# A change to a kernel

A Trainium2 kernel in raw Bass. Each change is traced through the code before it is run; then its result is given, and at the end why.

## The inputs

The reference program's inputs, by name, type and shape:

~~~text
x: float32 [6250, 512]
src: int32 [100000]
dst: int32 [100000]
L0_gnn_W_self1: float32 [512, 512]
L0_gnn_W_neigh1: float32 [512, 512]
L0_gnn_b1: float32 [512]
L0_gnn_W_self2: float32 [512, 512]
L0_gnn_W_neigh2: float32 [512, 512]
L0_gnn_b2: float32 [512]
L0_ffn_Wg: float32 [512, 8]
L0_ffn_W1: float32 [8, 512, 512]
L0_ffn_b1: float32 [8, 512]
L0_ffn_W2: float32 [8, 512, 512]
L0_ffn_b2: float32 [8, 512]
L0_ffn_gamma: float32 [8, 512]
L0_ffn_beta: float32 [8, 512]
~~~

## The kernel

This version passes the check below. Parts that the changes do not touch are left out, as marked.

~~~python
from contextlib import ExitStack
import numpy as np
import concourse.bass as bass
from concourse import mybir
F32 = mybir.dt.float32
F32R = mybir.dt.float32r
F16 = mybir.dt.float16
BF16 = mybir.dt.bfloat16
I32 = mybir.dt.int32
U32 = mybir.dt.uint32
ALU = mybir.AluOpType
ACT = mybir.ActivationFunctionType
AX = mybir.AxisListType
P = 128
N, D, E = 6250, 512, 100000
NE = 8
KC = D // P
NT = -(-N // P)
# ... lines 19 to 52 left out
LEAST = 2
YT = 2 * NT + LEAST * NE + 1
TQ = YT + 1
LQ = AHEAD + YT + TE
NB = NE * KC
NCH = NB // 2
SCAN0 = 4
SPLIT0 = SCAN0 + NCH + 4
assert SPLIT0 + NCH <= NT - 3
def start_of(g):
    return min(g * P, LAST)
def build(nc, x, src, dst, w_self1, w_neigh1, b1, w_self2, w_neigh2, b2, Wg, W1, eb1, W2, eb2, gamma, beta, out):
    xn_d = nc.dram_tensor("xn_scratch", (N, 2 * D), F16, kind="Internal").ap()
    h1_d = nc.dram_tensor("h1_scratch", (N, 2 * D), F16, kind="Internal").ap()
    xn2_d = nc.dram_tensor("xn2_scratch", (N, D), F32, kind="Internal").ap()
    gate_d = nc.dram_tensor("gate_scratch", (N, NE), F32, kind="Internal").ap()
    wsplit_d = nc.dram_tensor("expert_weights_scratch", (NCH, P, 2, 2, 2 * D), F16, kind="Internal").ap()
    wmax_d = nc.dram_tensor("weight_bounds_scratch", (P, 3), F32, kind="Internal").ap()
    with ExitStack() as ctx:
        def sem(name):
            return ctx.enter_context(nc.semaphore(name))
        def sbc(c, name, shape, dt=F32):
            return c.enter_context(nc.sbuf_tensor(name, shape, dt))
        def sb(name, shape, dt=F32):
            return sbc(ctx, name, shape, dt)
# ... lines 78 to 83 left out
        srcT = sb("srcT", [P, ETP], I32)
# ... lines 85 to 91 left out
        up_col = sb("up_col", [P, 2], F16)
# ... lines 93 to 96 left out
        bound_e = sb("bound_e", [P, 1], I32)
        inv2 = sb("inv2", [P, 1])
        sc2 = sb("sc2", [P, 1])
        sc2_e = sb("sc2_e", [P, 1], I32)
        re2 = sb("re2", [P, 1])
        rsel = sb("rsel", [2, 2])
        rseli = sb("rseli", [2, 2], I32)
        tab_tile = sb("tab_tile", [1, NT], I32)
# ... lines 105 to 111 stand in the diff
        idcode = sb("idcode", [P, NT])
        id_two = sb("id_two", [P, 2, 2], F32R)
        nobody = sb("nobody", [P, NT])
        tri = sb("tri", [P, NE, NE])
        lstq = sb("lstq", [P, LQ], I32)
        validq = sb("validq", [P, LQ])
        b1T = sb("b1T", [P, NE, KC])
# ... lines 119 to 124 left out
        wts_all = sb("wts", [P, 4, 2, KC, D], F32R)
        wts = [wts_all[:, 2 * i:2 * i + 2] for i in range(2)]
        wts_e = wts_all[:, 0:2].rearrange("p r h k n -> p r (h k n)").bitcast(F16).rearrange(
            "p r (c h m b n) -> p r c h m b n", c=2, h=2, m=2, b=2)
        store_all = sb("store_all", [P, 32, D])
        rows, w_raw = store_all[:, 0:SLOTS].bitcast(F16), store_all[:, 24:32].rearrange("p (m k) n -> p m k n", m=2)
        bias_all = sb("bias", [2, 2, D], F32R)
        bias = [bias_all[:, i, :] for i in range(2)]
        wg_s = sb("wg_s", [P, KC, NE])
# ... lines 134 to 136 left out
        with ExitStack() as c1:
            ln_in = [store_all[:, i * LN_ROWS:(i + 1) * LN_ROWS] for i in range(LN_IN)]
            ln_out = [store_all[:, LN_IN * LN_ROWS:(LN_IN + 1) * LN_ROWS].bitcast(F16) if i < 1 else
                      sbc(c1, f"ln_out{i}", [P, LN_ROWS, 2 * D], F16)[:] for i in range(LN_BUF)]
# ... lines 141 to 145 left out
            ed_i = sbc(c1, "ed_i", [EP, 2, EB, P], I32)
# ... lines 147 to 149 left out
            tid_i = sbc(c1, "tid_i", [EP, EB], I32)
            tid = sbc(c1, "tid", [EP, EB])
            thr_i = sbc(c1, "thr_i", [P, NT], I32)
# ... lines 153 to 155 left out
            iota_i = sbc(c1, "iota_i", [P, P], I32)
# ... lines 157 to 183 left out
            col_i = sbc(c1, "col_i", [P, COLS], I32)
            part_i = sbc(c1, "part_i", [P, 1], I32)
            part = sbc(c1, "part", [P, 1])
            ecol_i = sbc(c1, "ecol_i", [P, NE, NE], I32)
            erow_i = sbc(c1, "erow_i", [P, NE, NE], I32)
            ecol = sbc(c1, "ecol", [P, NE, NE])
            erow = sbc(c1, "erow", [P, NE, NE])
        with ExitStack() as c2:
            of_experts = sbc(c2, "of_experts", [P, 6 * 1024])
            sel = sbc(c2, "sel", [P, 2 * ST + 1, P], F16)
            sel_n = sbc(c2, "sel_n", [P, 2, P], F16)
            pair = of_experts[:, 0:D].bitcast(F16)
            agg_s = of_experts[:, 2 * D:3 * D]
            self_t = of_experts[:, D:2 * D].bitcast(F16)
            aT = sbc(c2, "aT", [P, 2, KC, P], F32R)
            sT = sbc(c2, "sT", [P, 2, KC, P], F32R)
# ... lines 200 to 203 left out
            w_halves = store_all[:, SLOTS:SLOTS + 4].rearrange("p a d -> p (a d)").bitcast(F16).rearrange(
# ... lines 205 to 207 left out
            scan_max = sbc(c2, "scan_max", [P, NCH, 2])
            scan_min = sbc(c2, "scan_min", [P, NCH, 2])
# ... lines 210 to 213 left out
            w_mask = sbc(c2, "w_mask", [P, 3], I32)
# ... lines 215 to 219 left out
            xT = w_raw[:, 1, 2].rearrange("p (k n) -> p k n", k=KC)
# ... lines 221 to 238 left out
            place_i = sbc(c2, "place_i", [P, 2], I32)
            row_i = sbc(c2, "row_i", [P, 2], I32)
            row_f = sbc(c2, "row_f", [P, 2])
            col_f = sbc(c2, "col_f", [P, 2])
            tq_i = sbc(c2, "tq_i", [1, TQ], I32)
            tq = sbc(c2, "tq", [1, TQ])
            ebase_i = sbc(c2, "ebase_i", [P, NE], I32)
            ebase = sbc(c2, "ebase", [P, NE])
        with ExitStack() as c3:
            m_x2, m_y2 = store_all[:, 13:15], store_all[:, 15:17]
            m_h, m_yb, m_n, m_ng = (store_all[:, i] for i in range(4))
# ... lines 250 to 256 stand in the diff
            m_r = sbc(c3, "m_r", [P, 1])
            m_rg = sbc(c3, "m_rg", [P, 1])
            m_b = sbc(c3, "m_b", [P, 1])
            m_g = sbc(c3, "m_g", [P, 2 * NE])
            m_gs = sbc(c3, "m_gs", [P, 1])
            idx_x = sbc(c3, "idx_x", [P, 2], I32)
            idx_g = sbc(c3, "idx_g", [P, 2], I32)
            idx_s = sbc(c3, "idx_s", [P, 2], I32)
            nrow = sbc(c3, "nrow", [P, NE])
            valid = sbc(c3, "valid", [P, NE, TE])
            ntile = sbc(c3, "ntile", [P, NE])
            t_tri = sbc(c3, "t_tri", [P, NE, NE])
            tcum = sbc(c3, "tcum", [P, NE])
            t_odd = sbc(c3, "t_odd", [1, 1], I32)
            t_cmp = sbc(c3, "t_cmp", [1, TQ, NE])
            t_e = sbc(c3, "t_e", [1, TQ])
            lst_d = sbc(c3, "lst_d", [P, NE, TE])
            lst_0 = sbc(c3, "lst_0", [P, NE])
            lall = sbc(c3, "lall", [P, NE, TE + 1])
            lst_v = sbc(c3, "lst_v", [P, NE, TE])
            lst = sbc(c3, "lst", [P, NE, TE], I32)
            gap, gexp, gsum, g0, g1 = (store_all[:, 18, i * NT:(i + 1) * NT] for i in range(5))
            gm, gm1 = (store_all[:, 19 + i, 0:NT * NE].rearrange("p (n e) -> p n e", e=NE) for i in range(2))
        ps = ctx.enter_context(nc.psum_tensor("ps", [P, 8, 512], F32))
# ... lines 281 to 289 left out
        mxT_p, mh_p, mhT_p, my_p = (ps[:, i, :] for i in range(4))
# ... lines 291 to 311 left out
        s_wraw = sem("s_wraw")
        s_wh = sem("s_wh")
        s_wl = sem("s_wl")
# ... lines 315 to 334 left out
        s_cnt = sem("s_cnt")
        M = {n: sem(f"m_{n}") for n in ("xT xHi xLo h hc hT hr hHi hLo y yb bst mv std r rg b norm gam out "
# ... lines 337 to 342 left out
        TAB_DONE = 36
        BOUNDED = 5
        SCALED = BOUNDED + 8
# ... lines 346 to 351 stand in the diff
        STORED = 16 * (NT + 1)
        CNT_DONE = 13
        ENDS = CNT_DONE - 3
        LISTED = 2 * NE + 2
        block = ctx.enter_context(nc.Block())
        def value(eng, cell, top):
            return eng.value_load(cell, min_val=0, max_val=top)
        def all_tiles(eng):
# ... lines 360 to 365 stand in the diff
                act.activation(wts[par][:, m, 0], w_raw[:, m], ACT.Copy).then_inc(s_whi, 1)
        def weights_lo(dve, n, par):
            for m in range(2):
                dve.wait_ge(s_whi, n * 2 + m + 1)
                dve.tensor_tensor(wts[par][:, m, 1], w_raw[:, m], wts[par][:, m, 0].bitcast(F32),
                                  ALU.subtract).then_inc(s_wlo, 1)
# ... lines 372 to 375 left out
        def all_xn(eng):
            for i in range(LN_BUF):
                eng.wait_ge(s_xn[i], 16 * (len(range(i, LN_CH, LN_BUF)) + (i == (LN_CH - 1) % LN_BUF)))
        def biases(dve):
# ... lines 380 to 386 left out
            dve.tensor_tensor(bias_all[:], bias_t[:], bias_raw[:], ALU.add).then_inc(s_bstep, 1)
# ... lines 388 to 391 left out
        def alone(eng, semaphore, v):
            eng.wait_ge(semaphore, v)
            eng.sem_inc(s_passed, 1)
        def within(v, top):
            return v if isinstance(v, int) else v.with_bounds(min_val=0, max_val=top)
        def layer(eng, l, hooks, step=None, ahead=0, opening=None, tail=None, loop_end=None, early=(), between={},
                  drain=None):
            head = HEAD[l]
            def cell(t, i):
                return t[0:1, i:i + 1] if isinstance(i, int) else t[0:1, bass.ds(i, 1)]
            def tiles_of(g):
                packed = value(eng, cell(tab_tile, g), ET * PACK + ET)
                return within(packed // PACK, ET), within(packed % PACK, ET)
            def tile(g, p, more={}, base=0):
                steps = step and not (isinstance(g, int) and g + ahead >= NT)
                if ahead:
                    e0, n = tiles_of(g)
                    with eng.If_lt(eng.to_reg(0), eng.to_reg(n)):
                        step(ST, g, p, value(eng, cell(tab_extra, g), NT * ET), within(e0 + ST, ETP - 1))
# ... lines 411 to 422 left out
                if ahead:
                    with eng.If_lt(eng.to_reg(0), eng.to_reg(n)):
                        x0 = value(eng, cell(tab_extra, g), NT * ET)
                        with eng.If_lt(eng.to_reg(1), eng.to_reg(n)):
                            with eng.Fori(1, n) as j:
                                step(ST, g, p, x0 + j, within(e0 + ST + j, ETP - 1))
                        loop_end(x0 + n)
                elif step:
                    with eng.If_lt(eng.to_reg(0), eng.to_reg(m)):
# ... lines 432 to 477 left out
        def _(sp):
# ... lines 479 to 561 left out
            sp.wait_ge(s_cnt, CNT_DONE)
# ... lines 563 to 573 left out
        def _(pool):
# ... lines 575 to 609 left out
            for l, rows_d in ((0, xn_d), (1, h1_d)):
# ... lines 611 to 615 left out
                for t in range(TT):
# ... lines 617 to 622 left out
                    pool.indirect_dma_start(
                        rows[:, t % SLOTS, :], None, rows_d,
                        bass.IndirectOffsetOnAxis(ap=srcT[:, t:t + 1], axis=0)).then_inc(s_rows[t % FLY], 16)
            def column(q):
                return lstq[:, q + AHEAD:q + AHEAD + 1] if isinstance(q, int) else lstq[:, bass.ds(q + AHEAD, 1)]
            def next_rows(q, half, landed):
                if landed is not None:
                    alone(pool, M["x"][half], landed)
                pool.tensor_copy(idx_x[:, half:half + 1], column(q)).then_inc(M["idx"], 1)
            def next_gates(q, half, landed):
                if landed is not None:
                    alone(pool, M["g"][half], landed)
                pool.tensor_copy(idx_g[:, half:half + 1], column(q)).then_inc(M["idxg"], 1)
            def next_places(q, half):
                pool.tensor_copy(idx_s[:, half:half + 1], column(q)).then_inc(M["idxs"], 1)
            def gather_x(q, half):
                if not (isinstance(q, int) and q < 2):
                    alone(pool, M["xT"], q - 1)
                alone(pool, M["idx"], q + 1)
                pool.indirect_dma_start(m_x2[:, half], None, xn2_d,
                                        bass.IndirectOffsetOnAxis(ap=idx_x[:, half:half + 1], axis=0)) \
                    .then_inc(M["x"][half], 16)
            def gather_gates(q, half):
                if not (isinstance(q, int) and q < 2):
                    alone(pool, M["gs"], q - 1)
                alone(pool, M["idxg"], q + 1)
                pool.indirect_dma_start(m_g[:, half * NE:(half + 1) * NE], None, gate_d,
                                        bass.IndirectOffsetOnAxis(ap=idx_g[:, half:half + 1], axis=0)) \
                    .then_inc(M["g"][half], 16)
            def scatter(q, half):
                if not (isinstance(q, int) and q == 0):
                    alone(pool, M["scat"], 16 * q)
                alone(pool, M["idxs"], q + 1)
                alone(pool, M["out"], q + 2)
                pool.indirect_dma_start(out, bass.IndirectOffsetOnAxis(ap=idx_s[:, half:half + 1], axis=0), m_y2[:, half], None,
# ... lines 658 to 670 stand in the diff
            next_rows(0, 0, None)
            gather_x(0, 0)
            next_rows(1, 1, None)
            gather_x(1, 1)
            pool.wait_ge(s_cnt, ENDS)
            places_of = [value(pool, tab_tiles[0:1, e:e + 1], YT - 1) + AHEAD for e in range(1, NE)]
            pool.wait_ge(s_lst, 3)
            for e, c in zip(range(1, NE), places_of):
                pool.wait_ge(s_lst, 2 * e + 1)
                pool.tensor_copy(lstq[:, bass.ds(c, TE)], lst[:, e, :]).then_inc(s_lst, 1)
                pool.wait_ge(s_lst, 2 * e + 2)
                pool.tensor_copy(validq[:, bass.ds(c, TE)], valid[:, e, :]).then_inc(s_lst, 1)
            own = pool.value_load(tab_end[0:1, 1:2], min_val=2 * NT, max_val=YT - 3)
            pool.wait_ge(s_lst, LISTED - 1)
            pool.tensor_copy(lstq[:, bass.ds(own + AHEAD, 1)], lstq[:, bass.ds(own + (AHEAD - 1), 1)]).then_inc(s_lst, 1)
            pool.wait_ge(s_lst, LISTED)
            next_rows(2, 0, 16)
            next_gates(0, 0, None)
            gather_x(2, 0)
            next_rows(3, 1, 16)
            pool.wait_ge(s_cnt, CNT_DONE)
            qT = all_tiles(pool)
            pool.wait_ge(s_gate_st, 48)
            for q in range(4):
                tile_m(q, q % 2, q // 2)
            with pool.Fori(2, within(qT // 2, YT // 2)) as q2:
# ... lines 697 to 702 stand in the diff
            alone(pool, M["scat"], 16 * (qe + 2))
            for half in range(2):
                alone(pool, M["x"][half], (qe + 6 - 2 * half) // 2 * 16)
        @block.scalar
        def _(act):
# ... lines 708 to 710 left out
            for j, lst in enumerate((src, dst)):
# ... lines 712 to 724 left out
            def ln_norm(c):
# ... lines 726 to 728 left out
                pn = slice(0, P if c < LN_CH - 1 else LN_LEFT)
# ... lines 730 to 744 left out
            for l in range(2):
                S = L[l]
                all_xn(act)
# ... lines 748 to 753 stand in the diff
                own, res_d, res = ((xn_d, h1_d, pair), (h1_d, out, x2_t))[l]
                act.dma_start(self_t[:], rows_at(own, 0)).then_inc(S["self"], 16)
                if l == 0:
# ... lines 757 to 760 left out
                def load_self(n, p):
                    if isinstance(n, int) and n >= NT:
                        return
                    alone(act, S["selfT"], n)
                    alone(act, S["self"], n * 16)
                    act.dma_start(self_t[:], rows_at(own, n)).then_inc(S["self"], 16)
                def load_x(n, p):
                    if not (isinstance(n, int) and n == 0):
                        alone(act, S["res"], n)
                        alone(act, S["xt"], n * 16)
                    act.dma_start(x_t, rows_at(x, n)).then_inc(S["xt"], 16)
                def store_res(n, p):
                    alone(act, S["res"], n + 1)
                    if not (isinstance(n, int) and n == 0):
                        alone(act, S["store"], n * 16)
                    for r in own_rows(n):
                        act.dma_start(rows_at(res_d, n)[r], res[r]).then_inc(S["store"], 16)
                def store_norm(n, p):
                    alone(act, S["xn2"], n + 1)
                    if not (isinstance(n, int) and n == 0):
                        alone(act, S["xst"], n * 16)
                    for r in own_rows(n):
                        act.dma_start(rows_at(xn2_d, n)[r], xn2_t[r]).then_inc(S["xst"], 16)
# ... lines 784 to 798 stand in the diff
                def load_bounds(c, p):
                    act.wait_ge(s_wmove, 16)
                    act.dma_start(of_experts[:, 3 * D:3 * D + 3 * P],
                                  wmax_d.rearrange("(a p) c -> a (p c)", a=1).to_broadcast([P, P * 3])).then_inc(s_wmove, 16)
                def store_split(c, p):
                    alone(act, s_wl, c + 3)
                    for h in range(2):
                        act.dma_start(wsplit_d[bass.ds(c, 1), :, h].rearrange("a p m n -> (a p) m n"),
                                      w_halves[:, h]).then_inc(s_wst, 16)
                def evac(g, p):
# ... lines 809 to 815 left out
                    act.activation(agg_s[:], agg_p[p], ACT.Identity,
                                   scale=by[:, g:g + 1] if isinstance(g, int) else
                                   by[:, bass.ds(g, 1)]).then_inc(S["evac"], 1)
# ... lines 819 to 826 left out
                def relu(n, p):
                    act.wait_ge(S["dense"], n + 1)
                    act.wait_ge(S["store"], n * 16)
                    act.activation(pair[:, 0:D], dense_p[l][p], ACT.Relu, scale=sc2[:, 0:1])
                    act.activation(h_t[:], dense_p[l][p], ACT.Relu, scale=sc2[:, 0:1]).then_inc(S["relu"], 1)
                def expert_hi(c, p):
                    alone(act, s_wraw, c * 32 + (NCH + 1) * 32)
# ... lines 834 to 869 left out
                if l == 0:
                    hooks[17] = [(relu, 1)]
                else:
# ... lines 873 to 880 stand in the diff
                act.wait_ge(M["h"], q)
                act.activation(m_xT[:, 0].rearrange("p k n -> p (k n)"), mxT_p, ACT.Identity, scale=UP).then_inc(M["xHi"], 1)
            def h_copy(q):
# ... lines 884 to 886 left out
            def h_relu(q, e):
                act.wait_ge(M["hT"], q + 1)
                act.wait_ge(M["hLo"], q)
                for k in range(KC):
                    bias = b1T[:, e, k:k + 1] if isinstance(e, int) else \
# ... lines 892 to 901 stand in the diff
                act.activation(m_std[:], m_mv[:, 1:2], ACT.Sqrt, bias=eps_col[:, 0:1],
                               scale=1.0).then_inc(M["std"], 1)
            def m_norm(q):
                act.wait_ge(M["b"], q + 1)
                act.wait_ge(M["gam"], q)
                act.activation(m_n, m_yb, ACT.Identity, bias=m_b[:, 0:1],
                               scale=m_rg[:, 0:1]).then_inc(M["norm"], 1)
            def expert_of_last(q):
                cell = tab_use[0:1, q:q + 1] if isinstance(q, int) else tab_use[0:1, bass.ds(q, 1)]
                return within(value(act, cell, (PACK + 1) * NE) % PACK, NE - 1)
            act.wait_ge(s_gate, 1)
# ... lines 913 to 940 stand in the diff
            def didv(ins, wait=False):
                kv[0] += 1
                ins.then_inc(s_constv, 1)
# ... lines 944 to 950 left out
            didv(dve.tensor_scalar(rsel[:, 1:2], rseli[:, 1:2], -2.0, 3.0, ALU.mult, ALU.add))
# ... lines 952 to 954 left out
            didv(dve.tensor_scalar(thr_hi[:], thr_lo[:], float(P), None, ALU.add))
# ... lines 956 to 966 left out
            didv(dve.tensor_scalar(idcode[:], thr[:], part[:, 0:1], -float(MID), ALU.add, ALU.add), wait=True)
# ... lines 968 to 980 left out
            def ln_stats(c):
                dve.wait_ge(s_ln_in[c % LN_IN], 16 * (c // LN_IN + 1 + (c == LN_CH - 1)))
                pn = slice(0, P if c < LN_CH - 1 else LN_LEFT)
# ... lines 984 to 1001 left out
            def ln_low(c):
                dve.wait_ge(s_ln_n, c + 1)
                pn = slice(0, P if c < LN_CH - 1 else LN_LEFT)
# ... lines 1005 to 1056 left out
            def tables2():
# ... lines 1058 to 1073 left out
                t(dve.scalar_tensor_tensor(out=tab_tile[:], in0=f_row[:], scalar=float(PACK), in1=n_row[:, 0:NT],
                                           op0=ALU.mult, op1=ALU.add), wait=False)
# ... lines 1076 to 1078 left out
                t(dve.tensor_tensor(ahead[:], tiles, over_b(b_first), ALU.subtract), wait=False)
                t(dve.scalar_tensor_tensor(out=base[:], in0=iota[0:EP, 0:NT], scalar=float(ST * PACK), in1=b_extra,
                                           op0=ALU.mult, op1=ALU.add))
                t(dve.tensor_scalar(in_win[:], ahead[:], 1.0, float(ST), ALU.add, ALU.min), wait=False)
                t(dve.tensor_scalar(in_more[:], ahead[:], float(1 - ST), 0.0, ALU.add, ALU.max))
                t(dve.tensor_tensor(in_more[:], in_more[:], over_b(b_more), ALU.min))
                t(dve.scalar_tensor_tensor(out=in_win[:], in0=in_win[:], scalar=float(PACK), in1=in_more[:],
                                           op0=ALU.mult, op1=ALU.add))
                t(dve.tensor_tensor(in_win[:], in_win[:], over_b(base[:]), ALU.add))
# ... lines 1088 to 1122 left out
            dve.sem_inc(s_wl, 2)
            dve.sem_inc(s_scan, 2)
            for l in range(2):
                S = L[l]
                all_xn(dve)
# ... lines 1128 to 1133 stand in the diff
                    dve.wait_ge(s_constv, CONSTV + 1)
                    dve.wait_ge(L[0]["rdeg"], NT)
                    dve.tensor_scalar(rdeg2[:], rdeg[:], re2[:, 0:1], None, ALU.mult).then_inc(s_rdeg2, 1)
                    dve.tensor_copy(run[:], ebase[:]).then_inc(s_constv, 1)
                    dve.wait_ge(s_constv, CONSTV + 3)
                def tile_iota(g, p):
                    dve.tensor_scalar(nodes_p[l][:, p, :], iota[:], start_col[:, g:g + 1] if isinstance(g, int) else
                                      start_col[:, bass.ds(g, 1)], None, ALU.add).then_inc(S["iota"], 1)
# ... lines 1142 to 1144 left out
                def selections(k, g, p, x, t):
# ... lines 1146 to 1155 left out
                    dve.tensor_tensor(
                        sel[:, s:s + w, :], nodes_p[l][:, p, :].unsqueeze(1).to_broadcast([P, w, P]),
                        dstT[:, bass.ds(t, w)].unsqueeze(2).to_broadcast([P, w, P]), ALU.is_equal) \
                        .then_inc(S["sel"] if k < ST else S["selx"], 1)
                def loop_end(x1):
                    alone(dve, S["selx"], x1)
# ... lines 1162 to 1168 left out
                def count(g, p):
# ... lines 1170 to 1172 left out
                    with nc.allow_low_precision(reason="whole numbers from 0 to ST are exact in float16"):
                        dve.tensor_reduce(out=sel_n[:, p, :], in_=sel[:, p * ST:(p + 1) * ST, :].rearrange("p k n -> p n k"),
                                          axis=AX.X, op=ALU.add).then_inc(S["seln"], 1)
                def over_degree(g, p):
                    dve.wait_ge(S["rdeg0"], g + 1)
                    dve.reciprocal(rdeg[:, g:g + 1] if isinstance(g, int) else rdeg[:, bass.ds(g, 1)],
                                   deg_m[:]).then_inc(S["rdeg"], 1)
                def low_half(n, p):
                    dve.wait_ge(S["relu"], n + 1)
                    dve.tensor_tensor(pair[:, D:2 * D], h_t[:], pair[:, 0:D], ALU.subtract).then_inc(S["res"], 1)
                def self_lo(n, p):
                    dve.wait_ge(S["selfHi"], n + 1)
                    dve.tensor_tensor(sT[:, 1].rearrange("p k n -> p (k n)"), sT_p,
                                      sT[:, 0].rearrange("p k n -> p (k n)").bitcast(F32),
                                      ALU.subtract).then_inc(S["selfLo"], 1)
                def agg_lo(n, p):
                    dve.wait_ge(S["aggHi"], n + 1)
                    dve.tensor_tensor(aT[:, 1].rearrange("p k n -> p (k n)"), aT_p,
                                      aT[:, 0].rearrange("p k n -> p (k n)").bitcast(F32),
                                      ALU.subtract).then_inc(S["aggLo"], 1)
                def scan(c, p):
                    alone(dve, s_wraw, c * 32 + 32)
                    for t, op in ((scan_max, ALU.max), (scan_min, ALU.min)):
                        i = dve.tensor_reduce(out=t[:, bass.ds(c, 1), :].rearrange("p a m -> p (a m)"), in_=raw_chunk[p],
                                              axis=AX.X, op=op)
                    i.then_inc(s_scan, 1)
                def own_bounds(c, p):
                    dve.wait_ge(s_scan, NCH + 2)
# ... lines 1201 to 1231 left out
                def expert_lo(c, p):
# ... lines 1233 to 1236 left out
                    i.then_inc(s_wl, 1)
                def residual(n, p):
# ... lines 1239 to 1242 left out
                    dve.scalar_tensor_tensor(out=x2_t[:], in0=dense_p[l][p], scalar=0.0, in1=x_t, op0=ALU.max,
                                             op1=ALU.add).then_inc(S["res"], 1)
# ... lines 1245 to 1270 left out
                def numbers(n, p):
# ... lines 1272 to 1274 left out
                    dve.tensor_scalar(of_node(n), ix8[:, 0:2], col_of(nobody, n), None, ALU.add).then_inc(S["e01"], 1)
# ... lines 1276 to 1281 left out
                def places(n, p):
# ... lines 1283 to 1288 left out
                    if isinstance(n, int) and n < 2:
                        dve.tensor_scalar(out_v[:], other_p, -1.0, float(P), ALU.mult, ALU.add).then_inc(s_pick, 1)
                def others(n, p):
                    dve.wait_ge(S["mask"], n + 1)
                    dve.tensor_tensor(out_s[:], mask[:, 0, :], mask[:, 1, :], ALU.add).then_inc(S["both"], 1)
                    if isinstance(n, int) and n < 2:
                        dve.sem_inc(s_pick, 1)
                        dve.wait_ge(S["both"], n + 1)
                        dve.tensor_scalar(out_m[:, n, :], out_s[:].bitcast(F32), -1.0, 1.0, ALU.mult, ALU.add).then_inc(s_pick, 1)
                def spares(n, p):
                    if isinstance(n, int) and n < 2:
# ... lines 1300 to 1302 left out
                        dve.tensor_scalar(out_r[:], out_w[:], -1.0, None, ALU.add).then_inc(s_pick, 1)
# ... lines 1304 to 1308 left out
                def positions(n, p):
                    dve.wait_ge(S["prod"], n + 1)
                    dve.tensor_reduce(out=place[:], in_=prod[:].rearrange("p j a e -> p j (a e)"), axis=AX.X, op=ALU.add).then_inc(S["place"], 1)
                    dve.tensor_tensor(run[:], run[:], pre_p[:, NE:2 * NE], ALU.add).then_inc(S["run"], 1)
# ... lines 1313 to 1321 left out
                def column(n, p):
                    dve.wait_ge(S["place"], n * PLACE + 4)
                    dve.tensor_tensor(col_f[:], place[:], row_f[:], ALU.subtract).then_inc(S["place"], 1)
# ... lines 1325 to 1337 left out
                def gate_gap():
                    dve.wait_ge(S["e01"], NT)
                    dve.tensor_tensor(gap, top2[:, 1, :], top2[:, 0, :], ALU.subtract).then_inc(s_gate, 1)
# ... lines 1341 to 1392 left out
                layer(dve, l, hooks, selections, ahead=1, loop_end=loop_end,
                      early=() if l else ((SCAN0, NCH, {14: [scan]}), (SPLIT0, NCH, {12: [expert_lo]})),
                      between={} if l else {0: {13: [other_weights]}, SCAN0 + NCH: {9: [own_bounds]}, SCAN0 + NCH + 2: {9: [weight_scales]}},
                      drain=drain if l else None)
            kc = [0]
            def cstep(ins):
                kc[0] += 1
                ins.then_inc(s_cnt, 1)
                dve.wait_ge(s_cnt, kc[0])
            def x_lo(q):
                dve.wait_ge(M["xHi"], q + 1)
                dve.scalar_tensor_tensor(out=m_xT[:, 1].rearrange("p k n -> p (k n)"), in0=mxT_p, scalar=UP,
                                         in1=m_xT[:, 0].rearrange("p k n -> p (k n)"), op0=ALU.mult,
                                         op1=ALU.subtract).then_inc(M["xLo"], 1)
# ... lines 1407 to 1410 left out
            cstep(dve.tensor_tensor(nrow[:], run[:], ebase[:], ALU.subtract))
# ... lines 1412 to 1415 left out
            pstep(dve.tensor_tensor(lst_0[:], lall[:, :, 1], lall[:, :, 0], ALU.subtract))
            pstep(dve.tensor_tensor(lst_0[:], lst_0[:], valid[:, :, 0], ALU.mult))
            pstep(dve.tensor_tensor(lall[:, :, 1], lst_0[:], lall[:, :, 0], ALU.add))
            def lists(es, out):
                pstep(dve.tensor_tensor(lst_d[:, es], lall[:, es, 1:TE + 1], lall[:, es, 0:TE], ALU.subtract))
                pstep(dve.tensor_tensor(lst_v[:, es], lst_d[:, es], valid[:, es], ALU.mult))
                return dve.scalar_tensor_tensor(out=out, in0=lst_v[:, es], scalar=float(MID), in1=lall[:, es, 0:TE],
                                                op0=ALU.add, op1=ALU.add)
            lists(0, lstq[:, AHEAD:AHEAD + TE]).then_inc(s_lst, 1)
            dve.tensor_copy(validq[:, AHEAD:AHEAD + TE], valid[:, 0, :]).then_inc(s_lst, 1)
            cstep(dve.tensor_reduce(out=ntile[:], in_=valid[0:P], axis=AX.X, op=ALU.add))
            cstep(dve.tensor_scalar(ntile[:], ntile[:], float(LEAST), None, ALU.max))
            cstep(dve.tensor_tensor(t_tri[:], tri[:], over_e(ntile[:]), ALU.mult))
            cstep(dve.tensor_reduce(out=tcum[:], in_=t_tri[:], axis=AX.X, op=ALU.add))
            dve.tensor_copy(tab_end[:, 1:2], tcum[0:1, NE - 1:NE])
            cstep(dve.tensor_copy(t_odd[:], tcum[0:1, NE - 1:NE]))
            cstep(dve.tensor_scalar(t_odd[:], t_odd[:], 1, None, ALU.bitwise_and))
# ... lines 1433 to 1438 stand in the diff
            gates()
            x_lo(0)
            cstep(dve.tensor_tensor(t_cmp[:], tq[:].unsqueeze(2).to_broadcast([1, TQ, NE]), over_q(tcum[0:1, :]),
                                    ALU.is_ge))
            cstep(dve.tensor_reduce(out=t_e[:], in_=t_cmp[:], axis=AX.X, op=ALU.add))
            dve.tensor_scalar(tab_use[:, 0:1], t_e[:, 0:1], float(PACK), None, ALU.mult)
            cstep(dve.scalar_tensor_tensor(out=tab_use[:, 1:TQ], in0=t_e[:, 1:TQ], scalar=float(PACK),
                                           in1=t_e[:, 0:TQ - 1], op0=ALU.mult, op1=ALU.add))
# ... lines 1447 to 1456 stand in the diff
                dve.scalar_tensor_tensor(out=m_yb, in0=my_p, scalar=y_sc[:, 0:1], in1=of_expert(0, e),
                                         op0=ALU.mult, op1=ALU.add).then_inc(M["yb"], 1)
            def m_stats(q):
                alone(dve, M["yb"], q + 1)
                dve.bn_stats(m_bst[:], m_yb).then_inc(M["bst"], 1)
            def m_moments(q):
                alone(dve, M["bst"], q + 1)
                dve.bn_aggr(m_mv[:], m_bst[:]).then_inc(M["mv"], 1)
            def m_gate(q, e, half, landed):
                alone(dve, M["g"][half], landed)
                dve.tensor_tensor(m_gs[:], m_g[:, bass.ds(half * NE + e, 1)],
                                  validq[:, q + AHEAD:q + AHEAD + 1] if isinstance(q, int) else
                                  validq[:, bass.ds(q + AHEAD, 1)], ALU.mult).then_inc(M["gs"], 1)
            def m_scales(q):
                dve.wait_ge(M["std"], q + 1)
                dve.reciprocal(m_r[:], m_std[:]).then_inc(M["r"], 1)
                dve.wait_ge(M["r"], q + 1)
                dve.wait_ge(M["gs"], q + 1)
                dve.tensor_tensor(m_rg[:], m_r[:], m_gs[:], ALU.mult).then_inc(M["rg"], 1)
                dve.wait_ge(M["rg"], q + 1)
                dve.scalar_tensor_tensor(out=m_b[:], in0=m_mv[:, 0:1], scalar=-1.0, in1=m_rg[:],
                                         op0=ALU.mult, op1=ALU.mult).then_inc(M["b"], 1)
            def times_gamma(q, e):
                dve.wait_ge(M["norm"], q + 1)
                dve.tensor_tensor(m_ng, m_n, of_expert(1, e), ALU.mult).then_inc(M["gam"], 1)
            def plus_beta(q, e, sent=None):
                alone(dve, M["gam"], q + 1)
                if not (isinstance(q, int) and q < 2):
                    dve.wait_ge(M["scat"], (q - 1 if sent is None else sent) * 16)
                dve.scalar_tensor_tensor(out=of_half(m_y2, q), in0=of_expert(2, e), scalar=m_gs[:, 0:1], in1=m_ng,
                                         op0=ALU.mult, op1=ALU.add).then_inc(M["out"], 1)
            def expert_before(q):
                cell = tab_use[0:1, q:q + 1] if isinstance(q, int) else tab_use[0:1, bass.ds(q, 1)]
                return within(value(dve, cell, (PACK + 1) * NE) % PACK, NE - 1)
# ... lines 1491 to 1530 stand in the diff
            pe.wait_ge(s_tab, 11)
            pe.transpose(ps[0:NT, 4, 0:EP], first_c[:], ident[0:EP, 0:EP])
            pe.transpose(ps[0:NT, 4, P:P + EP], end_c[:], ident[0:EP, 0:EP]).then_inc(s_tabT, 1)
# ... lines 1534 to 1564 left out
            for l in range(2):
# ... lines 1566 to 1571 left out
                def sums(k, g, p, x, t):
                    if k == ST:
                        pe.wait_ge(S["selx"], x + 1)
                        alone(pe, S["arr"], t + 1)
                    elif k % SELW == 0:
                        pe.wait_ge(S["sel"], g * NSEL + (k // SELW + 1))
                        alone(pe, S["arr"], t + min(SELW, ST - k))
# ... lines 1579 to 1675 left out
                hooks = {2 * k: [(dense(k), 1)] for k in range(2 * KC)}
# ... lines 1677 to 1683 left out
                def drain(z):
# ... lines 1685 to 1688 left out
                    for k in range(1, 2 * KC):
# ... lines 1690 to 1700 left out
            def x_t_m(q, half, landed):
                pe.wait_ge(M["x"][half], landed)
                pe.wait_ge(M["xLo"], q)
                for k in range(KC):
                    i = pe.transpose(mxT_p[:, k * P:(k + 1) * P], m_x2[:, half, k * P:(k + 1) * P], ident[:])
                i.then_inc(M["xT"], 1)
            def product_m(out_ap, w, lhs):
                for k in range(KC):
                    for a, b in ((0, 0), (1, 0), (0, 1)):
                        i = pe.matmul(out_ap, lhs[:, a, k, :], w(b, k), start=k == 0 and (a, b) == (0, 0),
                                      stop=k == KC - 1 and (a, b) == (0, 1))
                return i
            def mm1(q, w):
                pe.wait_ge(M["hc"], q)
                pe.wait_ge(M["xLo"], q + 1)
                product_m(mh_p, w(0), m_xT).then_inc(M["h"], 1)
            def h_t_m(q):
                pe.wait_ge(M["hc"], q + 1)
                pe.wait_ge(M["hr"], q)
# ... lines 1720 to 1729 stand in the diff
                return lambda m: lambda h, k: wts_e[:, bass.ds(e % 2, 1), k // 2, h, m, k % 2, :].rearrange("p r n -> p (r n)")
            def experts_of(q):
                cell = tab_use[0:1, q:q + 1] if isinstance(q, int) else tab_use[0:1, bass.ds(q, 1)]
                packed = value(pe, cell, (PACK + 1) * NE)
                return within(packed // PACK, NE), within(packed % PACK, NE - 1)
# ... lines 1735 to 1748 stand in the diff
            qT = all_tiles(pe)
            with pe.Fori(1, within(qT // 2, YT // 2)) as q2:
# ... lines 1751 to 1759 stand in the diff
    import concourse.bacc as bacc
    from concourse.bass_utils import run_bass_kernel_spmd
    nc = bacc.Bacc("TRN2", target_bir_lowering=False, num_devices=1)
# ... lines 1763 to 1771 left out
~~~

## The check

Each version is built for the chip and then run in the instruction-level simulator with its race detector on. The run must end, and the outputs must be finite and agree with the reference within bounds. A version can fail by a data race, a semaphore race, a deadlock, NaN or inf, wrong values, a read of memory that it has not written, or a refusal by the build. The simulator fills memory that was never written with NaN and refuses most reads of bytes that still belong to an earlier tile.

## Change 1, to the kernel above

~~~diff
--- before.py
+++ after.py
@@ -105,7 +105,7 @@
         tab_need = sb("tab_need", [1, ET // BATCH], I32)
         tab_extra = sb("tab_extra", [1, NT + 1], I32)
         tab_tiles = sb("tab_tiles", [1, NE + 1], I32)
-        tab_end = sb("tab_end", [1, 3], I32)
+        tab_end = sb("tab_end", [1, 4], I32)
         tab_use = sb("tab_use", [1, TQ], I32)
         rank0 = sb("rank0", [P, NE, TE])
         iota_c = sb("iota_c", [P, COLS])
@@ -250,7 +250,7 @@
             m_hr = store_all[:, 6].rearrange("p (k n) -> p k n", k=KC)
             gbb = store_all[:, 7:13].rearrange("p (r i) d -> p r i d", r=2)
             m_xT = sbc(c3, "m_xT", [P, 2, KC, P], F16)
-            m_hT = sbc(c3, "m_hT", [P, 2, KC, P], F16)
+            m_hT = sbc(c3, "m_hT", [P, 2, 2, KC, P], F16)
             m_bst = sbc(c3, "m_bst", [P, 6])
             m_mv = sbc(c3, "m_mv", [P, 2])
             m_std = sbc(c3, "m_std", [P, 1])
@@ -346,6 +346,7 @@
         NEED_DONE = 34
         EXPERT = 16 * (4 + 3)
         SPLIT_DONE = 32 * NCH + 1
+        RAW_DONE = 32 * (2 * NCH + 1)
         SCANNED = SCALED + 7
         SCALED_W = SCANNED + 12
         GATED = 8
@@ -360,6 +361,8 @@
             return eng.value_load(tab_tiles[0:1, NE:NE + 1], min_val=2 * NT, max_val=YT - 2)
         def last_but_one(eng):
             return eng.value_load(tab_end[0:1, 0:1], min_val=2 * NT - 2, max_val=YT - 4)
+        def third_last(eng):
+            return eng.value_load(tab_end[0:1, 2:3], min_val=2 * NT - 3, max_val=YT - 5)
         def weights_hi(act, n, par):
             act.wait_ge(s_raw, n * 32 + 32)
             for m in range(2):
@@ -658,13 +661,15 @@
                                         compute_op=ALU.add).then_inc(M["scat"], 16)
             def tile_m(q, half, pair):
                 gather_x(q + 3, 1 - half)
-                gather_gates(q, half)
+                if not isinstance(q, int) or q >= 1:
+                    gather_gates(q - 1, 1 - half)
                 next_rows(q + 4, half, pair * 16 + 32)
+                if not isinstance(q, int) or q >= 3:
+                    scatter(q - 3, 1 - half)
+                if not isinstance(q, int) or q >= 1:
+                    next_gates(q, half, None if isinstance(q, int) and q < 2 else pair * 16)
                 if not isinstance(q, int) or q >= 2:
-                    scatter(q - 2, half)
-                next_gates(q + 1, 1 - half, None if isinstance(q, int) and q == 0 else pair * 16 + half * 16)
-                if not isinstance(q, int) or q >= 1:
-                    next_places(q - 1, 1 - half)
+                    next_places(q - 2, half)
             pool.wait_ge(L[1]["store"], STORED)
             pool.wait_ge(L[1]["xst"], STORED)
             pool.wait_ge(s_lst, 2)
@@ -697,6 +702,9 @@
                 for half in range(2):
                     tile_m(q2 * 2 + half, half, q2)
             qe = last_but_one(pool)
+            gather_gates(qe + 1, 1)
+            scatter(third_last(pool), 1)
+            next_places(qe, 0)
             scatter(qe, 0)
             next_places(qe + 1, 1)
             scatter(qe + 1, 1)
@@ -748,6 +756,7 @@
                 if l == 1:
                     act.wait_ge(L[0]["store"], STORED)
                     act.wait_ge(L[0]["selfT"], NT)
+                    act.wait_ge(s_wraw, RAW_DONE)
                 else:
                     act.wait_ge(s_wset, 1)
                     act.wait_ge(s_boundP, 1)
@@ -784,15 +793,17 @@
                 def load_raw(c, p):
                     for m, w in enumerate((W1, W2)):
                         act.dma_start(raw_chunk[p][:, m].rearrange("p (b n) -> p b n", b=2),
-                                      w.rearrange("e (c b p) n -> (e c) p b n", b=2, p=P)[bass.ds(c, 1)]
+                                      w.rearrange("e (c b p) n -> (e c) p b n", b=2, p=P)[slice(c, c + 1) if isinstance(c, int) else bass.ds(within(c, NCH - 1), 1)]
                                       .rearrange("a p b n -> (a p) b n")).then_inc(s_wraw, 16)
                 def load_scan(c, p):
                     alone(act, s_scan, c + 1)
                     load_raw(c, p)
-                def load_split(c, p):
+                def load_first(c, p):
                     act.wait_ge(s_bound, SCANNED + 1)
-                    alone(act, s_wl, c + 1)
-                    load_raw(c, p)
+                    load_raw(0, 1 - p)
+                def load_next(c, p):
+                    alone(act, s_wl, c + 2)
+                    load_raw((c + 1) % NCH, 1 - p)
                 def store_bounds(c, p):
                     act.wait_ge(s_bound, SCANNED)
                     act.dma_start(wmax_d[:, :], w_abs3[:]).then_inc(s_wmove, 16)
@@ -873,8 +884,8 @@
                     hooks.update({4: [(sqrt2, 2)], 6: [(norm2, 2)], 8: [(store_norm, 2)], 10: [(xT_copy, 2)], 3: [(load_x, 1)]})
                 layer(act, l, hooks, early=() if l else
                       ((SCAN0, NCH, {4: [load_scan]}),
-                       (SPLIT0, NCH, {4: [load_split], 11: [expert_hi], 14: [store_split]})),
-                      between={SCAN0 + NCH: {12: [store_bounds]}, SCAN0 + NCH + 1: {12: [load_bounds]}},
+                       (SPLIT0, NCH, {11: [expert_hi], 12: [load_next], 14: [store_split]})),
+                      between={SCAN0 + NCH: {12: [store_bounds]}, SCAN0 + NCH + 1: {12: [load_bounds]}, SPLIT0 - 1: {4: [load_first]}},
                       drain=drain if l else None)
             def x_hi(q):
                 act.wait_ge(M["xT"], q + 1)
@@ -892,10 +903,11 @@
                         b1T[:, bass.ds(e, 1), k:k + 1].rearrange("p a k -> p (a k)")
                     i = act.activation(m_hr[:, k, :], mhT_p[:, k * P:(k + 1) * P], ACT.Relu, bias=bias)
                 i.then_inc(M["hr"], 1)
-            def h_hi(q):
+            def h_hi(q, half):
                 act.wait_ge(M["hr"], q + 1)
-                act.wait_ge(M["y"], q + 1)
-                act.activation(m_hT[:, 0].rearrange("p k n -> p (k n)"), m_hr[:].rearrange("p k n -> p (k n)"),
+                if not isinstance(q, int) or q >= 1:
+                    act.wait_ge(M["y"], q)
+                act.activation(m_hT[:, half, 0].rearrange("p k n -> p (k n)"), m_hr[:].rearrange("p k n -> p (k n)"),
                                ACT.Copy).then_inc(M["hHi"], 1)
             def m_sqrt(q):
                 act.wait_ge(M["mv"], q + 1)
@@ -913,28 +925,30 @@
             act.activation(gexp, gap, ACT.Exp).then_inc(s_gate, 1)
             act.wait_ge(s_b1P, 2)
             x_hi(0)
-            def tile_m(q):
+            def tile_m(q, half):
                 if not isinstance(q, int) or q >= 1:
                     h_relu(q - 1, 0 if isinstance(q, int) and q <= LEAST else expert_of_last(q))
-                    h_hi(q - 1)
-                if not isinstance(q, int) or q >= 2:
-                    m_sqrt(q - 2)
+                    h_hi(q - 1, 1 - half)
+                if not isinstance(q, int) or q >= 3:
+                    m_sqrt(q - 3)
                 h_copy(q)
-                if not isinstance(q, int) or q >= 2:
-                    m_norm(q - 2)
                 x_hi(q + 1)
-            for q in range(3):
-                tile_m(q)
-            act.wait_ge(s_cnt, CNT_DONE)
+                if not isinstance(q, int) or q >= 3:
+                    m_norm(q - 3)
+            for q in range(4):
+                if q == 3:
+                    act.wait_ge(s_cnt, CNT_DONE)
+                tile_m(q, q % 2)
             qT = all_tiles(act)
-            with act.Fori(3, qT) as q:
-                tile_m(q)
+            with act.Fori(2, within(qT // 2, YT // 2)) as q2:
+                for half in range(2):
+                    tile_m(q2 * 2 + half, half)
             qe = last_but_one(act)
             h_relu(qe + 1, expert_of_last(qe + 2))
-            h_hi(qe + 1)
-            for i in range(2):
-                m_sqrt(qe + i)
-                m_norm(qe + i)
+            h_hi(qe + 1, 1)
+            for q in (third_last(act), qe, qe + 1):
+                m_sqrt(q)
+                m_norm(q)
         @block.vector
         def _(dve):
             kv = [0]
@@ -1128,6 +1142,7 @@
                 if l == 1:
                     dve.wait_ge(L[0]["store"], STORED)
                     dve.wait_ge(s_wst, SPLIT_DONE)
+                    dve.wait_ge(s_wraw, RAW_DONE)
                     dve.wait_ge(s_const, CONST + 2)
                     dve.tensor_copy(ebase[:], ebase_i[:]).then_inc(s_constv, 1)
                     dve.tensor_copy(tq[:], tq_i[:]).then_inc(s_constv, 1)
@@ -1433,6 +1448,7 @@
             cstep(dve.tensor_scalar(tcum[0:1, NE - 1:NE], t_odd[:], tcum[0:1, NE - 1:NE], None, ALU.add))
             dve.tensor_copy(tab_tiles[:, 1:NE + 1], tcum[0:1, :])
             dve.tensor_scalar(tab_end[:, 2:3], tcum[0:1, NE - 1:NE], -3.0, None, ALU.add)
+            dve.tensor_scalar(tab_end[:, 3:4], tcum[0:1, NE - 1:NE], -4.0, None, ALU.add)
             cstep(dve.tensor_scalar(tab_end[:, 0:1], tcum[0:1, NE - 1:NE], -2.0, None, ALU.add))
             pstep(lists(slice(1, NE), lst[:, 1:NE, :]))
             dve.sem_inc(s_lst, 1)
@@ -1447,10 +1463,10 @@
             assert kc[0] == CNT_DONE
             def of_expert(i, e):
                 return gbb[:, bass.ds(e % 2, 1), i, :].rearrange("p a d -> p (a d)")
-            def h_lo(q):
+            def h_lo(q, half):
                 dve.wait_ge(M["hHi"], q + 1)
-                dve.tensor_tensor(m_hT[:, 1].rearrange("p k n -> p (k n)"), m_hr[:].rearrange("p k n -> p (k n)"),
-                                  m_hT[:, 0].rearrange("p k n -> p (k n)"), ALU.subtract).then_inc(M["hLo"], 1)
+                dve.tensor_tensor(m_hT[:, half, 1].rearrange("p k n -> p (k n)"), m_hr[:].rearrange("p k n -> p (k n)"),
+                                  m_hT[:, half, 0].rearrange("p k n -> p (k n)"), ALU.subtract).then_inc(M["hLo"], 1)
             def add_b2(q, e):
                 dve.wait_ge(M["y"], q + 2)
                 dve.wait_ge(M["norm"], q)
@@ -1491,40 +1507,40 @@
             dve.sem_inc(M["out"], 1)
             qT = all_tiles(dve)
             def tile_m(q, half, pair):
-                two = not isinstance(q, int) or q >= 2
-                if two:
-                    e = expert_before(q - 1)
-                    add_b2(q - 2, e)
-                    m_stats(q - 2)
-                    m_gate(q - 2, e, half, pair * 16)
-                    m_moments(q - 2)
+                three = not isinstance(q, int) or q >= 3
+                if three:
+                    e = expert_before(q - 2)
+                    add_b2(q - 3, e)
+                    m_stats(q - 3)
+                    m_gate(q - 3, e, 1 - half, pair * 16 if half else within((pair - 1) * 16, 16 * YT))
+                    m_moments(q - 3)
                 if not isinstance(q, int) or q >= 1:
-                    h_lo(q - 1)
-                if two:
-                    m_scales(q - 2)
-                    times_gamma(q - 2, e)
+                    h_lo(q - 1, 1 - half)
+                if three:
+                    m_scales(q - 3)
                 x_lo(q + 1)
-                if two:
-                    plus_beta(q - 2, e)
+                if three:
+                    times_gamma(q - 3, e)
+                    plus_beta(q - 3, e)
             for q in range(4):
                 tile_m(q, q % 2, q // 2)
             with dve.Fori(2, within(qT // 2, YT // 2)) as q2:
                 for half in range(2):
                     tile_m(q2 * 2 + half, half, q2)
             qe = last_but_one(dve)
-            sent = dve.value_load(tab_end[0:1, 2:3], min_val=2 * NT - 3, max_val=YT - 5)
-            for i in range(2):
-                q = qe + i
+            third = third_last(dve)
+            sent = dve.value_load(tab_end[0:1, 3:4], min_val=2 * NT - 4, max_val=YT - 6)
+            for i, q in enumerate((third, qe, qe + 1)):
                 e = expert_before(q + 1)
                 add_b2(q, e)
                 m_stats(q)
-                m_gate(q, e, i, qe // 2 * 16 + 16)
+                m_gate(q, e, (i + 1) % 2, qe // 2 * 16 + (16 if i else 0))
                 m_moments(q)
                 if i == 0:
-                    h_lo(qe + 1)
+                    h_lo(qe + 1, 1)
                 m_scales(q)
                 times_gamma(q, e)
-                plus_beta(q, e, sent + i)
+                plus_beta(q, e, sent + i if i else sent)
         @block.tensor
         def _(pe):
             pe.wait_ge(s_const, CONST)
@@ -1720,10 +1736,10 @@
                 for k in range(KC):
                     i = pe.transpose(mhT_p[:, k * P:(k + 1) * P], m_h[:, k * P:(k + 1) * P], ident[:])
                 i.then_inc(M["hT"], 1)
-            def mm2(q, w):
+            def mm2(q, w, half):
                 pe.wait_ge(M["yb"], q)
                 pe.wait_ge(M["hLo"], q + 1)
-                product_m(my_p, w(1), m_hT).then_inc(M["y"], 1)
+                product_m(my_p, w(1), m_hT[:, half]).then_inc(M["y"], 1)
             def weights_of(e):
                 if isinstance(e, int):
                     return lambda m: lambda h, k: wts_e[:, e % 2, k // 2, h, m, k % 2, :]
@@ -1735,14 +1751,14 @@
             pe.sem_inc(M["y"], 1)
             x_t_m(0, 0, 16)
             def tile_m(q, half, pair):
-                e, e_before = (0, 0) if isinstance(q, int) and q < LEAST else experts_of(q)
+                e = 0 if isinstance(q, int) and q < LEAST else experts_of(q)[0]
                 if not isinstance(q, int) or q >= 1:
                     h_t_m(q - 1)
                 pe.wait_ge(s_wset, e + 3)
                 mm1(q, weights_of(e))
                 x_t_m(q + 1, 1 - half, pair * 16 + (16 + half * 16))
-                if not isinstance(q, int) or q >= 1:
-                    mm2(q - 1, weights_of(e_before))
+                if not isinstance(q, int) or q >= 2:
+                    mm2(q - 2, weights_of(experts_of(q - 1)[1]), half)
             for q in range(2):
                 tile_m(q, q, 0)
             pe.wait_ge(s_cnt, CNT_DONE)
@@ -1751,9 +1767,10 @@
                 for half in range(2):
                     tile_m(q2 * 2 + half, half, q2)
             ql = last_but_one(pe) + 1
-            w = weights_of(experts_of(ql)[0])
+            e, e_before = experts_of(ql)
             h_t_m(ql)
-            mm2(ql, w)
+            mm2(ql - 1, weights_of(e_before), 0)
+            mm2(ql, weights_of(e), 1)
 _INS = ['x', 'src', 'dst', 'L0_gnn_W_self1', 'L0_gnn_W_neigh1', 'L0_gnn_b1', 'L0_gnn_W_self2', 'L0_gnn_W_neigh2',
         'L0_gnn_b2', 'L0_ffn_Wg', 'L0_ffn_W1', 'L0_ffn_b1', 'L0_ffn_W2', 'L0_ffn_b2', 'L0_ffn_gamma', 'L0_ffn_beta']
 def kernel(**inputs):
~~~

### Trace

1. The hunks in order.
   - `tab_end` grows to 4 cells. `m_hT` gains a slot axis, going from 2048 to 4096 bytes per partition.
   - `RAW_DONE` and `third_last` are new.
   - Pool: gate gathers, scatters and place copies move one tile later, with a new drain.
   - ACT and DVE wait on `s_wraw` before layer 1. `load_split` becomes `load_first` plus `load_next`.
   - `h_hi` and `h_lo` take a half, and `h_hi` waits for `y` at q.
   - The ACT and DVE norm stages go from q-2 to q-3.
   - PE: `mm2` goes from q-1 to q-2, with a new drain.

2. Raw chunks. NCH = 8·4/2 = 16, SCAN0 = 4, SPLIT0 = 24.
   - `load_first` runs at tile 23 and loads chunk 0 into `1 - p`, the parity of tile 24. Its wait on `SCANNED + 1` is the one the old load used.
   - `expert_hi(c)` needs (c+17)·32. Sixteen scan loads plus chunk 0 give 17·32 at c = 0, as required.
   - `load_next(c)` is at hook 12, after `expert_hi(c)` at hook 11, so no later load can help to meet that count.
   - `load_next(c)` overwrites the buffer of c-1 and waits for `s_wl >= c + 2`. With the initial 2, that means `expert_lo` 0..c-1 are done.
   - At c = 15 it loads chunk 0 again. Total loads are 16 + 1 + 16 = 33, so 33·32 = 1056 = `RAW_DONE`.
   - How `layer` dispatches `between` is left out; key 23 lies in the gap 20..23, whose other keys are already used.

3. Does the index stay legal? W1 seen as `(e c)` has 8·2 = 16 rows. `(c + 1) % NCH` is bounded by 15, and the integer case uses a slice.

4. Slots of `m_hT`.
   - `h_hi(q)` waits for `y >= q`. PE adds one first, so mm2 of 0..q-2 are complete, and q-2 is the last reader of slot q%2.
   - ACT tile q calls `h_hi(q - 1, 1 - half)`, DVE calls `h_lo(q - 1, 1 - half)`, and PE calls `mm2(q - 2, ..., half)`. The parities agree.
   - `m_hT[:, half]` leaves [P, 2, KC, P], which `lhs[:, a, k, :]` indexes correctly.
   - `m_hr` is still guarded by `M["hLo"], q` in `h_relu`.

5. First tiles on PE. Tiles 0 and 1 run no mm2. Tile 2 comes after the `CNT_DONE` wait and runs mm2(0) with `experts_of(1)[1]`, which is t_e[0].
   - mm2(0) waits for `hLo >= 1`, supplied by DVE tile 1.
   - DVE tile 3 does `add_b2(0)`, needing `y >= 2`: the initial 1 plus mm2(0).
   - ACT waits for `CNT_DONE` before tile 3, its first `tab_use` read.

6. Middle tile q, tested for a cycle.
   - PE: `h_t_m(q-1)` needs hc q from ACT tile q-1. mm1(q) needs `x_lo(q)` from DVE tile q-1. mm2(q-2) needs `yb >= q-2`, from `add_b2(q-3)` at the head of DVE tile q.
   - That `add_b2` needs mm2(q-3), from PE tile q-1, and `m_norm(q-4)`, from ACT tile q-1.
   - ACT: `m_sqrt(q-3)` needs mv from the head of DVE tile q. `h_copy` needs mm1(q). `x_hi(q+1)` needs `x_t_m(q+1)`, which precedes mm2(q-2). `m_norm(q-3)` needs b, given before `x_lo`.
   - DVE then waits for `xHi`, and next for `norm`. No cycle appears among these three.

7. PSUM: mxT is released by xLo, mh by hc, mhT by hr, and my by yb. The moved mm2 keeps `pe.wait_ge(M["yb"], q)`, so each bank is still handed over by semaphore.

8. Can a weight set be waited for too early? mm1 of the first tile q of expert e needs set e, in the slot of e-2. Since LEAST = 2, the last tile of e-2 is at most q-3, and its mm2 was issued in PE tile q-1.
   - Biases and gammas are narrower. `plus_beta(q-3)` now follows `x_lo(q+1)`, which needs PE beyond mm1(q). If the loader waits for `out` of e-2 and expert e-1 has exactly two tiles, that closes a cycle.
   - The loader's lines are left out. About 12500 picks over eight experts average some 12 tiles each, so a two-tile expert needs strongly skewed gates.

9. Pool gates. Tile q gathers q-1 after `gs >= q-2`, given by `m_gate(q-3)` in DVE tile q, whose own gather came in Pool tile q-2.
   - idxg has q increments by then. `next_gates(q)` waits for pair·16, the landing of q-2, before overwriting its index.
   - `m_gate(q-3)` wants pair·16 on half 0 for odd q, and (pair-1)·16 on half 1 for even q. For q = 3 this is 16. For q = 4, gates(1) gives 16 = (2-1)·16.

10. Pool scatters. `scatter(q-3)` wants idxs q-2, which places 0..q-3 supply, and out q-1, which is the initial 1 plus q-2 results.
    - It waits for scat 16(q-3), so scatter(q-4) has finished before `next_places(q-2, half)` rewrites that index.
    - `plus_beta(q-3)` waits for 16(q-4), so scatter(q-5) has released its half of `m_y2`.

11. Drain, with T tiles, T even, qe = T-2.
    - PE loop: mm2 up to T-3. Then mm2(T-2) in slot 0 and mm2(T-1) in slot 1.
    - ACT: `h_hi(T-1, 1)` needs `y >= T-1`, met by mm2(0..T-3). Then the norms of T-3, T-2 and T-1.
    - DVE: T-3 takes half 1 with qe/2·16; the two others take qe/2·16+16. Waits on scat are 16(T-4), 16(T-3), 16(T-2), each one fewer than the tile number. `h_lo(T-1, 1)` comes before the `add_b2(T-2)` on which mm2(T-1) waits, and `hHi` does not depend on it.
    - Pool: gates(T-1), scatter(T-3), places(T-2), scatter(T-2), places(T-1), scatter(T-1). The final 16·T matches.

12. Who writes `tab_end[2]` before ACT and Pool read it? DVE does, ahead of a `cstep`, and both readers have passed `CNT_DONE`. Cell 3 is likewise before that step. Ranges T-3 and T-4 fit their bounds.

13. Overlay: c3 comes to roughly 19 KB, under the 24 KB of `of_experts` at the start of c2. Later c3 tensors shift by 2 KB onto other c2 bytes. The new slot covers `agg_s`, whose PE reads precede phase three. The waits before the early DVE table writes are partly left out.

14. All printed counts match. The riskiest new access is the write of an `m_hT` slot while an older mm2 may be reading it; `act.wait_ge(M["y"], q)` closes it. What remains is a possible hang with a two-tile expert, and the shifted overlay. The forecast is a pass.

Verdict before the run: it passes the check (chance of passing: 77 in 100).

### Result

The version passed the check. It also gave the right result on a Trainium2 chip.

## Why change 1 passed

A near version failed with a semaphore race:

~~~text
SemaphoreRace: Activation (I-17203) waits for semaphore $128 s_wraw >= 544, which can be met by Activation (I-17132) (incremented it to 528), Activation (I-17133) (incremented it to 544) and also by Activation (I-17193) (incremented it to 560), Activation (I-17194) (incremented it to 576): on hardware the wait may pass after either.
~~~

From that version to this one:

~~~diff
--- before.py
+++ after.py
@@ -885,5 +885,5 @@
                 layer(act, l, hooks, early=() if l else
                       ((SCAN0, NCH, {4: [load_scan]}),
-                       (SPLIT0, NCH, {2: [load_next], 11: [expert_hi], 14: [store_split]})),
+                       (SPLIT0, NCH, {11: [expert_hi], 12: [load_next], 14: [store_split]})),
                       between={SCAN0 + NCH: {12: [store_bounds]}, SCAN0 + NCH + 1: {12: [load_bounds]}, SPLIT0 - 1: {4: [load_first]}},
                       drain=drain if l else None)
~~~

The place most easily broken is the raw-weight stream, where every load increments the one semaphore `s_wraw`. `expert_hi` waits with `alone(act, s_wraw, c * 32 + (NCH + 1) * 32)`. For c = 0 that is 17·32 = 544: sixteen scan chunks plus chunk 0.

The near version ran `load_next` at hook 2, before `expert_hi` at hook 11. Chunk 1 was then already issued when the wait for 544 stood. The message says exactly this: the wait can be met by 528 and 544 (chunk 0) and also by 560 and 576 (chunk 1). Here `{11: [expert_hi], 12: [load_next], ...}` issues chunk c+1 only after ACT has passed the wait for chunk c, so at most one chunk is outstanding at any such wait.

The deciding rule is the message's. The Trainium skill's page on DMA bandwidth and descriptors gives the chip ground: a DMA's engines finish independently, so with two DMAs in flight on one semaphore the later one's early completions can fill the earlier one's count.

The buffer is also safe: `alone(act, s_wl, c + 2)`, with 2 preset, means `expert_lo` 0..c-1 have finished before the half of chunk c-1 is overwritten. The unused last load makes 33 chunks, and both layer-1 waits use `RAW_DONE` = 1056.

The trace in hindsight. The forecast was right. Step 2 decided it: it placed `load_next` "at hook 12, after `expert_hi(c)` at hook 11, so no later load can help to meet that count", which is the ordering the near version lacked. Step 14 ranked the `m_hT` slot as riskiest, though the near version's fault was on `s_wraw`. Step 2 left the dispatch of `between` unseen, step 8 the loader, step 13 `TE` and some waits. The passing runs settle the dispatch and the shifted overlay for this input. They do not settle step 8: if the left-out loader waits for the `out` of expert e-2, an expert with exactly two tiles could hang; not run as far as the page shows.

To carry over. When a prefetch is moved ahead on a semaphore shared by successive DMAs, check that it is issued only after the wait for the previous chunk has passed, or after the increments which that wait counts, and not merely that the buffer it overwrites is free.
